# A change to a kernel

A Trainium2 kernel in raw Bass. Each change is traced through the code before it is run; then its result is given, and at the end why.

## The inputs

The reference program's inputs, by name, type and shape:

~~~text
L0_attn_x: float32 [2, 1024, 128]
L0_attn_Wq: float32 [128, 128]
L0_attn_bq: float32 [128]
L0_attn_Wk: float32 [128, 128]
L0_attn_bk: float32 [128]
L0_attn_Wv: float32 [128, 128]
L0_attn_bv: float32 [128]
L0_attn_Wo: float32 [128, 128]
L0_attn_bo: float32 [128]
L0_attn_attn_scale: float32 [1]
L0_ffn_gate_weight: float32 [32, 128]
L0_ffn_e_score_correction_bias: float32 [32]
L0_ffn_experts_gate_up: float32 [32, 128, 128]
L0_ffn_experts_down: float32 [32, 128, 64]
L0_ffn_shared_gate_w: float32 [128, 128]
L0_ffn_shared_up_w: float32 [128, 128]
L0_ffn_shared_down_w: float32 [128, 128]
~~~

## The kernel

This version passes the check below. Parts that the changes do not touch are left out, as marked.

~~~python
import concourse.bass as bass
from concourse import mybir
from concourse.alu_op_type import AluOpType as ALU
from contextlib import ExitStack
P = 128
B, T, C = 2, 1024, 128
HEADS, D = 16, 8
CHUNK = 64
E, I, TOP_K = 32, 64, 6
N_GROUP, TOPK_GROUP = 8, 4
ROUTE_SCALE = 2.5
EPS = 1e-5
BANK = 512
# ... lines 14 to 16 left out
KT = T // P
HG = 4
GPB = HEADS // HG
NG = B * GPB
STRIP = P // HG
NS = 3
NPAIR = E // 2
WIDE_G = N_GROUP + 8 - TOPK_GROUP
WIDE_E = E + 8 - TOP_K
NU = NPAIR + 1
ROWS_QK = 48
HALF_ROWS = 64
# ... lines 29 to 68 stand in the diff
        + [("out", 1, t) for t in range(QUAD)] + [("turn", 1, 0), ("x1T", 0, 0), ("proj", 1, 0), ("logit", 0, 0),
                                                  ("x1T", 1, 0), ("logit", 1, 0), ("comb", 0, 0), ("comb", 1, 0)])
COMB = TAIL.index(("comb", 0, 0))
TAIL_AT = dict(zip([*range(1, 15), 19, 21, 31, 32], range(len(TAIL))))
NORM_AT = (8, 15)
ROUTER_AT, ROUTER_SLICES = 22, 8
# ... lines 75 to 86 stand in the diff
    i = {"e": 0, "m": 0, "v": 0, "t": 0}
# ... lines 88 to 94 stand in the diff
            if start > until:
                return
            act_todo.remove((what, g, n, ready, cost))
# ... lines 98 to 132 stand in the diff
    while any(i[k] < len(s) for k, s in streams.items()):
        run_act(t)
        ready = [(f(), rank, k) for rank, (k, f, s) in enumerate(
            (("t", ready_t, tt), ("m", ready_m, mm), ("e", ready_e, ev), ("v", ready_v, vv))) if i[k] < len(s)]
        now = [c for c in ready if c[0] <= t]
        if not now and act_todo and min(c[0] for c in ready) > min(max(a[3], act) for a in act_todo):
            run_act(min(max(a[3], act) for a in act_todo))
            continue
        when, _, k = min(now, key=lambda c: c[1]) if now else min(ready)
        t = max(t, when)
        if k == "e":
            g, n = ev[i[k]]
            c, js = EXPU[n]
            cols = len(js) * QCOLS[c]
            t += cols / 2.4 + 60
# ... lines 148 to 165 stand in the diff
            if kind == "x1T":
                masks_before.append(sum(x_done.get((g, EXPS_UP_TO[c] - 1), 1e18) <= t - 1500
                                        for g in range(NG) for c in range(NB) if DIAGONAL[c]))
            t += {"proj": 900, "logit": 400, "comb": 250}.get(kind, 250)
            tail_ready = t + lag[kind]
            if kind == "proj":
                x1_ready = t + 3500
            if TAIL[i[k] + 1][0] == "x1T":
                tail_ready = max(tail_ready, x1_ready)
            if kind in ("turn", "x1T", "logit", "comb"):
                act_todo.append(("t", 0, i[k], t + hop, 500))
        else:
# ... lines 178 to 187 stand in the diff
    return pe_order, act_order, masks_before, t
def build(nc, a, out):
    f32, bf16, f32r = mybir.dt.float32, mybir.dt.bfloat16, mybir.dt.float32r
    ACT, AX = mybir.ActivationFunctionType, mybir.AxisListType
    ctx = ExitStack()
    with ctx:
        def sb(name, shape, dt):
            return ctx.enter_context(nc.sbuf_tensor(name, shape, dt))
        def sem(name):
            return ctx.enter_context(nc.semaphore(name))
        ident = sb("ident", [P, P], f32)
        ident_of = [sb(f"ident_of_{n}", [P, P], bf16) for n in range(2)]
        mask_of = [sb(f"mask_of_{n}", [P, P], bf16) for n in range(2)]
        wo = sb("wo", [P, C], f32)
        bq, bk, bqs = (sb(n, [P, 1], f32) for n in ("bq", "bk", "bqs"))
        scale = sb("scale", [P, 1], f32)
        ones = sb("ones", [1, P], f32)
# ... lines 205 to 211 stand in the diff
        Vg = sb("Vg", [P, 2, KT, HG, STRIP], f32)
        rows_q = sb("rows_q", [P, NS, PER_HALF * T], bf16)
# ... lines 214 to 222 stand in the diff
        mv = sb("mv", [P, NT, 2], f32)
        ve, half, rstd = (sb(n, [P, NT], f32) for n in ("ve", "half", "rstd"))
        csum, cs2 = sb("csum", [P, KT], f32), sb("cs2", [P, KT], f32)
        with ExitStack() as early:
            def first(name, shape, dt):
# ... lines 228 to 241 left out
        at = [0]
# ... lines 243 to 251 left out
        ps = ctx.enter_context(nc.psum_tensor("ps", [P, 8 * BANK], f32))
        def bank(n, cols=BANK, at=0):
            return ps[:, n * BANK + at:n * BANK + at + cols]
# ... lines 255 to 257 left out
        ones_set = sem("ones_set")
        mask_consts_loaded = sem("mask_consts_loaded")
        v_consts_loaded = sem("v_consts_loaded")
# ... lines 261 to 267 stand in the diff
        split_steps = sem("split_steps")
        parts_ready = sem("parts_ready")
        parts_stored = [sem("parts_stored_0"), sem("parts_stored_1")]
        v_projected = sem("v_projected")
        v_ready = sem("v_ready")
# ... lines 273 to 283 stand in the diff
        exps_ready = sem("exps_ready")
        values_ready = sem("values_ready")
        values_used = sem("values_used")
        output_copied = [sem("output_copied_0"), sem("output_copied_1")]
        unit_split_steps = sem("unit_split_steps")
# ... lines 289 to 320 left out
        scr = a["scratch"]
        def pairs(i):
            return i - (i + NU - 1) // NU
        def wait_read(eng, i):
            if i % NU:
                eng.wait_ge(gated_ready, pairs(i + 1))
# ... lines 327 to 339 stand in the diff
        STORE_AT = {at + 9: n for at, n in SUM_AT.items() if n < NC - 2}
        ROOT_AT = {NORM_AT[0] + 1: (2, 2 * QUAD), NORM_AT[1] + 1: (3, 3 * QUAD),
                   **{at + 2: (4 + n, QUAD * n) for at, n in SUM_AT.items()}, NC * NU: (7, 3 * QUAD)}
        def tail_bank(b, k):
            which = k % 2 if b == 0 else 1
            return tail_read[which], bank(6 + which)
# ... lines 346 to 349 left out
        def load_row_tensor(eng, g, which):
            b, r = g // GPB, slice((g % GPB) * STRIP, (g % GPB + 1) * STRIP)
            s, dst = g % NS, (rows_q, rows_k)[which]
            for half_ in range(2):
                js, at = slice(half_ * PER_HALF, (half_ + 1) * PER_HALF), half_ * HALF_ROWS
                part = scr[which, b, :, r, :].rearrange("h (d j) t -> h d j t", d=D)[:, :, js, :]
                part = part.rearrange("h d j t -> h d (j t)")
                if which == 0:
                    spans = ((0, 24, part), (24, 16, part[0:2]), (40, 8, part[0]))
                else:
                    spans = ((0, 24, part[0:1].to_broadcast([3, D, PER_HALF * T])),
                             (24, 16, part[1:2].to_broadcast([2, D, PER_HALF * T])), (40, 8, part[2]))
# ... lines 362 to 368 stand in the diff
        def _(sp):
            def load_chunk(n):
                sp.dma_start(xT[:, n * BANK:(n + 1) * BANK],
                             a["xT"][:, n * BANK:(n + 1) * BANK]).then_inc(xT_loaded[n], 16)
            load_chunk(0)
            sp.dma_start(wq[:, :], a["wqT"]).then_inc(wq_loaded, 16)
            sp.dma_start(bq[:, :], a["bq"]).then_inc(proj_loaded, 16)
            sp.dma_start(scale[:, :], a["attn_scale"].to_broadcast([P, 1])).then_inc(proj_loaded, 16)
            sp.dma_start(wk[:, :], a["wkT"]).then_inc(proj_loaded, 16)
            sp.dma_start(bk[:, :], a["bk"]).then_inc(proj_loaded, 16)
            for n in range(1, NC):
                load_chunk(n)
            for of, name in ((ident_of, "ident_bf16"), (mask_of, "mask_qk")):
                for n in range(2):
                    src = a[name][n * HALF_ROWS:(n + 1) * HALF_ROWS, :].unsqueeze(0)
                    sp.dma_start(of[n][:, :], src.to_broadcast([2, HALF_ROWS, P])).then_inc(mask_consts_loaded, 16)
            sp.dma_start(wv[:, :], a["wvT"]).then_inc(v_consts_loaded, 16)
            sp.dma_start(bvr[0:1, :], a["bv"]).then_inc(v_consts_loaded, 16)
            sp.dma_start(ident[:, :], a["ident"]).then_inc(v_consts_loaded, 16)
            def load_rows(g):
                if g == GPB:
                    sp.wait_ge(parts_stored[1], 16 * NC)
                load_row_tensor(sp, g, 0)
                load_row_tensor(sp, g, 1)
            for n in range(2 * NC):
                q_or_k, n4 = n % 2, n // 2
                sp.wait_ge(parts_ready, n + 1)
# ... lines 396 to 398 left out
                if n == NC - 1:
                    sp.wait_ge(parts_stored[0], 16 * NC)
                    sp.wait_ge(slot0_cleared, 2)
                    load_row_tensor(sp, 0, 0)
            sp.wait_ge(slots_cleared, 2 * (NS - 1))
            for g in range(1, NS):
                load_rows(g)
            sp.dma_start(x[:, :, :], a["x"].rearrange("(n p) c -> p n c", p=P)).then_inc(tail_consts_loaded, 16)
            sp.dma_start(wo[:, :], a["woT"]).then_inc(tail_consts_loaded, 16)
            sp.dma_start(bob[:, :], a["bo"].to_broadcast([P, C])).then_inc(tail_consts_loaded, 16)
# ... lines 409 to 425 stand in the diff
                             yy[:, n % 2, :, :]).then_inc(out_stored[n % 2], 16)
# ... lines 427 to 433 stand in the diff
                for _ in range(3):
                    if u < NU:
                        load_unit(u)
                        u += 1
            sp.wait_ge(exp_scores, NE * (NG - 2))
            for n in range(NC):
                sp.wait_ge(comb_stored[n], 16)
                for u in range(NPAIR):
# ... lines 442 to 444 left out
                    if p >= CB:
                        q = p - CB
                        sp.wait_ge(hidden_ready, q + q // NPAIR + 2)
                    for e in range(2):
                        sp.dma_start(comb_rows[e * I:(e + 1) * I, p % CB, :],
                                     a["weights"][2 * u + e:2 * u + e + 1, n * BANK:(n + 1) * BANK]
                                     .to_broadcast([I, BANK])).then_inc(comb_rows_loaded[p % CB], 16)
            store_output(NC - 2)
            store_output(NC - 1)
            for s in range(2):
                sp.wait_ge(out_stored[s], 16 * NC // 2)
        @block.gpsimd
        def _(pool):
# ... lines 458 to 466 left out
            def values(g):
                pool.wait_ge(v_ready, 2 * (g // GPB + 1))
                if g >= 2:
                    pool.wait_ge(values_used, NB * (g - 1))
                c0 = (g % GPB) * STRIP
                src = V[:, (g // GPB) * KT:(g // GPB + 1) * KT, c0:c0 + STRIP]
                pool.tensor_copy(Vg[:, g % 2, :, :, 0:D],
                                 src.rearrange("p k (j d) -> p k j d", d=D)).then_inc(values_ready, 1)
                pool.wait_ge(values_ready, g + 1)
            def mask(g, c):
                pool.wait_ge(exps_ready, NE * g + EXPS_UP_TO[c])
                at = QCOLS[c] - P
                v = probs[:, c % SLOTS, :, :]
                first_chunk = v[0:CHUNK, :, at:at + P].rearrange("p j (c t) -> p j c t", c=2)
                second_chunk = v[CHUNK:P, :, at + CHUNK:at + P]
                pool.affine_select(out=first_chunk, in_=first_chunk, compare_op=ALU.is_ge, fill=0.0, base=0,
                                   pattern=[[0, HG], [-2 * P, 2], [1, CHUNK]], channel_multiplier=-1).then_inc(squares_masked, 1)
                n = 2 * (NDIAG * g + DIAG_BEFORE[c])
                pool.wait_ge(squares_masked, n + 1)
                pool.affine_select(out=second_chunk, in_=second_chunk, compare_op=ALU.is_ge, fill=0.0, base=0,
# ... lines 487 to 496 stand in the diff
                pool.wait_ge(var_ready, n + 1)
                pool.tensor_tensor(rstd[:, at:at + k], ve[:, at:at + k], half[:, at:at + k],
                                   ALU.pow).then_inc(rstd_ready, 1)
                pool.wait_ge(rstd_ready, n + 1)
            values(0)
            pool.wait_ge(tail_consts_loaded, 16 * 5)
            pool.tensor_tensor(x[:, :, :], x[:, :, :], bob[:, :].unsqueeze(1).to_broadcast([P, NT, C]),
                               ALU.add).then_inc(x_biased, 1)
# ... lines 505 to 510 stand in the diff
                    mask(g, c)
                    done = DIAG_BEFORE[c] + 1
# ... lines 513 to 523 stand in the diff
        def _(act):
            act.wait_ge(proj_loaded, 64)
            act.activation(bqs[:, :], bq[:, :], ACT.Copy, scale=scale[:, 0:1]).then_inc(bq_scaled, 1)
            act.wait_ge(bq_scaled, 1)
            for n in range(2 * NC):
# ... lines 529 to 532 left out
                act.activation(q32[:, n % 2, :], bank(n % 2), ACT.Identity, **how).then_inc(proj_copied, 1)
                act.activation(parts[:, n, 0, :], bank(n % 2), ACT.Identity, **how).then_inc(proj_copied, 1)
# ... lines 535 to 537 left out
            for n in range(NC):
                act.wait_ge(v_projected, n + 1)
                act.copy(V[:, 4 * n:4 * n + 4, :], bank(n).rearrange("p (t c) -> p t c", c=C)).then_inc(v_ready, 1)
            def exponentials(g, n):
                c, js = EXPU[n]
                cols, per = QCOLS[c], len(js)
                act.wait_ge(exp_scores, NE * g + n + 1)
                if NB * g + c >= SLOTS:
                    act.wait_ge(values_used, NB * g + c - SLOTS + 1)
                src = ps[:, (n % 2) * 2 * BANK:(n % 2 + 1) * 2 * BANK].rearrange("p (h n) -> p h n", h=2)
                dst = probs[:, c % SLOTS, :, 0:cols].rearrange("p (h j) n -> p h j n", h=2)
                if per > 1:
                    src = src[:, :, 0:per * cols].rearrange("p h (j n) -> p h j n", j=per)
                else:
# ... lines 552 to 558 stand in the diff
                n, (o, src) = 2 * b + q, tail_bank(b, k)
                if kind == "turn":
                    act.wait_ge(out_by_channel, n + 1)
                    act.copy(attT[:, :], src).then_inc(o, 1)
                elif kind == "x1T":
                    act.wait_ge(x1_by_channel, n + 1)
                    if n == 0:
                        act.wait_ge(values_ready, NG)
                    act.copy(x1hi[:, n * BANK:(n + 1) * BANK], src).then_inc(x1_high, 1)
                elif kind == "logit":
# ... lines 569 to 571 left out
                    first, second = ex[:, 0:QUAD * E], ex[:, QUAD * E:]
                    if q == 0:
                        act.copy(first, src[:, 0:QUAD * E]).then_inc(o, 1)
                    else:
                        act.activation(second, src[:, 0:QUAD * E], ACT.Exp, scale=-1.0).then_inc(o, 1)
                        k0 = TAIL.index(("logit", 0, 0))
                        act.wait_ge(tail_bank(b, k0)[0], tail_count(b, k0))
                        act.activation(first, first, ACT.Exp, scale=-1.0).then_inc(first_exps, 1)
                elif kind == "comb":
                    act.wait_ge(comb_by_expert, n + 1)
                    cols = slice(n * BANK, (n + 1) * BANK)
                    act.copy(combT[:, cols], src[0:E, :]).then_inc(o, 1)
# ... lines 584 to 592 left out
            def expert_sum(n):
# ... lines 594 to 596 left out
                act.copy(moT[:, n % 2, :], bank(ACC)).then_inc(sum_copied, 1)
            for i in range(NC * NU + 1):
# ... lines 599 to 602 left out
                if i < NC * NU:
# ... lines 604 to 606 left out
                    act.activation(sg[:, i % 2, :], bank(i % 2), ACT.Silu).then_inc(silu_ready, 1)
# ... lines 608 to 611 left out
        def _(dve):
            dve.memset(ones[:, :], 1.0).then_inc(ones_set, 1)
            for at in (HALF_ROWS // 2, 3 * HALF_ROWS // 2):
                dve.memset(rows_k[at:at + HALF_ROWS // 2, 0, :].bitcast(f32), ONES).then_inc(slot0_cleared, 1)
            for n in range(2 * NC):
                s = n % 2
                dve.wait_ge(proj_copied, 2 * n + 2)
                dve.tensor_tensor(r32[:, s, :], q32[:, s, :], parts[:, n, 0, :], ALU.subtract).then_inc(split_steps, 1)
                dve.wait_ge(split_steps, 2 * n + 1)
                dve.tensor_copy(parts[:, n, 1, :], r32[:, s, :]).then_inc(split_steps, 1)
# ... lines 622 to 659 stand in the diff
            dve.tensor_tensor(gate_lo[:, :], gate_w[:, :], gate_hi[:, :], ALU.subtract).then_inc(gate_split, 1)
            dve.wait_ge(x_biased, 1)
# ... lines 662 to 665 left out
            def output(b, k):
                _, q, i = TAIL[k]
# ... lines 668 to 676 left out
                dve.tensor_tensor(att[:, i * C:(i + 1) * C].rearrange("p (h d) -> p h d", d=D), o[:, :, 0:D],
                                  rec[:, t % 2, :].unsqueeze(2).to_broadcast([P, HEADS, D]),
                                  ALU.mult).then_inc(done, 1)
            def residual(b, k):
# ... lines 681 to 683 left out
                dve.tensor_tensor(quad, src.rearrange("p (t c) -> p t c", c=C), quad, ALU.add).then_inc(done, 1)
# ... lines 685 to 701 left out
            def x1_low(b, k):
                n, (done, src) = 2 * b + TAIL[k][1], tail_bank(b, k)
                dve.wait_ge(x1_high, n + 1)
                cols = slice(n * BANK, (n + 1) * BANK)
                dve.tensor_tensor(x1lo[:, cols], src, x1hi[:, cols], ALU.subtract).then_inc(done, 1)
            sc3, sfc3 = (v.rearrange("p (t e) -> p t e", e=E) for v in (sc, sfc))
            per = E // N_GROUP
# ... lines 709 to 817 left out
            for i in range(NC * NU):
# ... lines 819 to 836 left out
                else:
                    dve.tensor_tensor(hh[:, i % 2, :], bank(2 + i % 2), sg[:, i % 2, :],
                                      ALU.mult).then_inc(hidden_ready, 1)
# ... lines 840 to 842 left out
        def _(pe):
# ... lines 844 to 854 left out
            def project_values(n):
# ... lines 856 to 859 left out
                for t in range(4):
                    tt = 4 * n + t
                    pe.matmul(bank(n, P, t * P), xT[:, tt * P:(tt + 1) * P], wv[:, :],
# ... lines 863 to 907 stand in the diff
                    pe.wait_ge(exps_ready, NE * g + n - 1)
                for a_, j in enumerate(js):
                    for half_ in range(2):
                        r = slice(half_ * HALF_ROWS, half_ * HALF_ROWS + K_EXP)
                        q0 = j * T + upper * BANK
                        mm = pe.matmul(bank((n % 2) * 2 + half_, cols, a_ * cols),
                                       rows_k[r, s, j * T + kt * P:j * T + (kt + 1) * P],
                                       rows_q[r, s, q0:q0 + cols],
                                       start=True, stop=True, tile_position=(half_ * HALF_ROWS, 0))
                mm.then_inc(exp_scores, 1)
            def values(g, c):
                (kt, upper), cols = BLOCKS[c], QCOLS[c]
# ... lines 920 to 942 stand in the diff
                    if q == 0 and i == 0:
                        for h in range(2):
                            pe.wait_ge(output_copied[h], GPB * (b + 1))
                    t = QUAD * q + i
                    for g in range(GPB):
                        mm = pe.transpose(dst[:, g * P:(g + 1) * P], oT[:, b * GPB + g, t * P:(t + 1) * P],
                                          ident[:, :])
                    mm.then_inc(out_by_token, 1)
                elif kind == "turn":
                    last = TAIL.index(("out", q, QUAD - 1))
                    wait_step(pe, b, last)
                    wait_step(pe, b, last - 1)
                    for t in range(QUAD):
                        mm = pe.transpose(dst[:, t * P:(t + 1) * P], att[:, t * C:(t + 1) * C], ident[:, :])
                    mm.then_inc(out_by_channel, 1)
                elif kind == "proj":
                    wait_step(pe, b, TAIL.index(("turn", q, 0)))
                    for t in range(QUAD):
                        mm = pe.matmul(dst[:, t * P:(t + 1) * P], attT[:, t * P:(t + 1) * P], wo[:, :],
                                       start=True, stop=True)
                    mm.then_inc(projected, 1)
                elif kind == "x1T":
                    pe.wait_ge(x1_normed, QUAD * (n + 1))
                    for t in range(QUAD):
                        mm = pe.transpose(dst[:, t * P:(t + 1) * P], x[:, QUAD * n + t, :], ident[:, :])
                    mm.then_inc(x1_by_channel, 1)
                elif kind == "logit":
                    wait_step(pe, b, TAIL.index(("x1T", q, 0)))
                    pe.wait_ge(gate_split, 2)
                    for t in range(QUAD):
                        cols = slice((QUAD * n + t) * P, (QUAD * n + t + 1) * P)
# ... lines 974 to 976 left out
                        mm = pe.matmul(o, x1lo[:, cols], gate_hi[:, :], start=False, stop=True)
                    mm.then_inc(logits_ready, 1)
                else:
                    pe.wait_ge(comb_ready, b + 1)
                    for t in range(QUAD):
                        mm = pe.transpose(dst[0:E, t * P:(t + 1) * P], comb3[:, QUAD * q + t, :], ident[:, :])
                    mm.then_inc(comb_by_expert, 1)
            def up(i):
                n, u = i // NU, i % NU
                cols = slice(n * BANK, (n + 1) * BANK)
                for half_, dst, ready in ((0, bank(i % 2), gates_ready), (1, bank(2 + i % 2), ups_ready)):
# ... lines 988 to 991 left out
                    w = slice(half_ * P, (half_ + 1) * P)
                    pe.matmul(dst, w_hi[:, u, w], x1hi[:, cols], start=True, stop=False)
                    pe.matmul(dst, w_hi[:, u, w], x1lo[:, cols], start=False, stop=False)
                    pe.matmul(dst, w_lo[:, u, w], x1hi[:, cols], start=False, stop=True).then_inc(ready, 1)
            for kind, g, n in pe_order:
# ... lines 997 to 1004 stand in the diff
                    if g == NG - 1 and i in (0, 1):
                        if i == 0:
                            pe.wait_ge(unit_split_steps, 2 * NU)
                            pe.wait_ge(exps_ready, NE * NG)
# ... lines 1009 to 1012 left out
            def down(i):
# ... lines 1014 to 1019 left out
                pe.matmul(bank(ACC), w_down[:, u, :], hh[:, i % 2, :], start=u == 0,
                          stop=u == NU - 1).then_inc(down_done, 1)
            def back(n):
# ... lines 1023 to 1027 left out
                for t in range(QUAD):
                    mm = pe.transpose(bank(BACK, P, t * P), moT[:, n % 2, t * P:(t + 1) * P], ident[:, :])
# ... lines 1030 to 1044 left out
def kernel(**inputs):
# ... lines 1046 to 1057 left out
    at = np.arange(P)
    qb, kb = (at // CHUNK * CHUNK)[:, None], (at // CHUNK * CHUNK)[None, :]
    masked = (qb >= kb) & (at[None, :] - at[:, None] - 2 * (kb - qb) >= 1)
# ... lines 1061 to 1080 left out
    a["scratch"] = nc.dram_tensor("scratch", (2, B, 3, C, T), mb.dt.bfloat16).ap()
# ... lines 1082 to 1086 left out
~~~

## The check

Each version is built for the chip and then run in the instruction-level simulator with its race detector on. The run must end, and the outputs must be finite and agree with the reference within bounds. A version can fail by a data race, a semaphore race, a deadlock, NaN or inf, wrong values, a read of memory that it has not written, or a refusal by the build. The simulator fills memory that was never written with NaN and refuses most reads of bytes that still belong to an earlier tile.

## Change 1, to the kernel above

~~~diff
--- before.py
+++ after.py
@@ -29,40 +29,53 @@
 K_EXP = ROWS_QK + 3
 PER_HALF = HG // 2
 ONES = float.fromhex("0x1.007f000000000p+0")
-def max_pairs():
-    pairs = []
-    for qt in range(KT - 1, -1, -1):
+PART_QT = ((3, 2, 1, 0), (6, 5, 4))
+PART_KEYS = HG * KT // 2
+def max_cells(part):
+    units = [[(j, q, P * qt if q == qt else P * q + BANK, P, b * 2 * P + j * P, q == qt)
+              for b, q in enumerate((qt, 3)) for j in range(2)] for qt in (KT - 1,) if part == 0]
+    for qt in PART_QT[part]:
         n = T - P * qt
         first, second = min(n, BANK), n - min(n, BANK)
-        if qt == KT - 1:
-            pairs.append([(j, q, P * qt if q == qt else P * q + BANK, P, b * 2 * P + j * P, q == qt)
-                          for b, q in enumerate((qt, 3)) for j in range(2)])
-            continue
         for k0, m in ((P * qt, first), (P * qt + BANK, second)):
             if m == 2 * P:
-                pairs.append([(j, qt, k0, m, j * m, k0 == P * qt) for j in range(2)])
+                units.append([(j, qt, k0, m, j * m, k0 == P * qt) for j in range(2)])
             elif m > P:
-                pairs += [[(j, qt, k0, m, 0, k0 == P * qt)] for j in range(2)]
-    return pairs
+                units += [[(j, qt, k0, m, 0, k0 == P * qt)] for j in range(2)]
+    return units
+def max_entries():
+    entries, waiting = [], []
+    for g in range(NG):
+        for part in range(2):
+            units = [("unit", g, part, cells, half_) for cells in max_cells(part) for half_ in range(2)]
+            entries += units[0:TOP_AFTER] + waiting + units[TOP_AFTER:]
+            waiting = [("top", g, part, None, None)]
+    return entries + waiting
+TOP_AFTER = 2
+MAX_RING = 3
+ENTRIES = max_entries()
+NM = sum(2 * len(max_cells(part)) for part in range(2))
+READS_THROUGH, TOPS_THROUGH = ([sum(e[0] == kind for e in ENTRIES[:k + 1]) for k in range(len(ENTRIES))]
+                               for kind in ("unit", "top"))
+FIRST_OF = {e[1]: k for k, e in reversed(list(enumerate(ENTRIES))) if e[0] == "unit"}
+LAST_OF = {(e[1], e[2]): k for k, e in enumerate(ENTRIES) if e[0] == "unit"}
 def blocks():
-    return [(kt, 1) for kt in range(KT - 1, KT // 2 - 1, -1)] + [(kt, 0) for kt in range(KT - 1, -1, -1)]
+    return [(kt, 0) for kt in range(KT - 1, -1, -1)] + [(kt, 1) for kt in range(KT - 1, KT // 2 - 1, -1)]
 BLOCKS = blocks()
 NB = len(BLOCKS)
-UPPER = KT // 2
+LOWER = KT
 QCOLS = [P * (kt + 1) - BANK if h else min(BANK, P * (kt + 1)) for kt, h in BLOCKS]
-DIAGONAL = [kt // UPPER == h for kt, h in BLOCKS]
+DIAGONAL = [kt // (KT // 2) == h for kt, h in BLOCKS]
 NDIAG = sum(DIAGONAL)
 DIAG_BEFORE = [sum(DIAGONAL[:c]) for c in range(NB)]
 SLOTS = 4
 def exp_units():
     return [(c, js) for c, m in enumerate(QCOLS) for js in (((0, 1),) if 2 * m <= BANK else ((0,), (1,)))]
-MAXP, EXPU = max_pairs(), exp_units()
-NP = len(MAXP)
-NM = 2 * NP
+EXPU = exp_units()
 NE = len(EXPU)
 EXPS_UP_TO = [sum(u[0] <= c for u in EXPU) for c in range(NB)]
-MAX_RING = 3
-V_AFTER = {3: 0, 7: 1, 11: 2, 15: 3}
+V_AFTER = {8: 0, 14: 1, 20: 2, 26: 3}
+RAW_SLOTS = 6
 QUAD = 4
 CB = 4
 TAIL = ([("out", 0, t) for t in range(QUAD)] + [("turn", 0, 0), ("proj", 0, 0)]
@@ -75,12 +88,12 @@
 LAST = -3e38
 def attention_order():
     ev = [(g, n) for g in range(NG) for n in range(NE)]
-    mm = [(g, n) for g in range(NG) for n in range(NP + 1)]
+    mm = [(0, k) for k in range(len(ENTRIES))]
     vv = [(g, n) for g in range(NG) for n in range(NB)]
-    hop, rows_latency, load = 240, 7000, 7500
+    hop, rows_latency, load = 240, 6500, 7500
     LEAD = 1.5
-    t = act = dve = tail_ready = 0.0
-    e_done, x_done, m_first, m_done, v_done = {}, {}, {}, {}, {}
+    t = act = dve = pool = tail_ready = 0.0
+    e_done, x_done, m_done, v_done, top_done, masked = {}, {}, {}, {}, {}, {}
     copied = {(-1, 0): 0.0, (-1, 1): 0.0}
     act_todo, pe_order, act_order, masks_before = [], [], [], []
     tt = [(0, n) for n in range(COMB)]
@@ -88,7 +101,7 @@
     lag = {"out": 800, "turn": 900, "proj": 1100, "x1T": 1500, "logit": 700, "comb": 0}
     streams = {"e": ev, "m": mm, "v": vv, "t": tt}
     def run_act(until):
-        nonlocal act
+        nonlocal act, pool
         while act_todo:
             what, g, n, ready, cost = min(act_todo, key=lambda a: max(a[3], act))
             start = max(ready, act)
@@ -98,35 +111,42 @@
             act = start + cost
             act_order.append((what, g, n))
             {"x": x_done, "c": copied, "t": {}}[what][g, n] = act + hop
-    def block_before(g, c, n):
-        c += NB * g - n
-        return c // NB, c % NB
+            if what == "x":
+                c = EXPU[n][0]
+                if DIAGONAL[c] and n == EXPS_UP_TO[c] - 1:
+                    pool = max(pool, act + hop) + 1250
+                    masked[g, c] = pool + hop
+                    if c == NB - 1:
+                        pool += 4000
     def ready_e():
         k = i["e"]
         g, n = ev[k]
-        out = max(m_done.get((g, NP), 1e18) + rows_latency, x_done.get(ev[k - 2], 1e18) if k >= 2 else 0)
-        last = block_before(g, EXPU[n][0], SLOTS)
-        if last[0] >= 0:
-            out = max(out, v_done.get(last, 1e18) - 300)
+        c = EXPU[n][0]
+        out = max(top_done.get((g, BLOCKS[c][1]), 1e18) + rows_latency, x_done.get(ev[k - 2], 1e18) if k >= 2 else 0)
+        last = NB * g + c - SLOTS
+        if last >= 0:
+            out = max(out, v_done.get((last // NB, last % NB), 1e18) - 300)
         return out
     def ready_m():
         k = i["m"]
-        g, n = mm[k]
-        if k / (NP + 1) - i["e"] / NE > LEAD and i["e"] < len(ev):
+        kind, g, part, _, _ = ENTRIES[k]
+        if k / (NM + 2) - i["e"] / NE > LEAD and i["e"] < len(ev):
             return 1e18
-        out = m_first.get(mm[k - 1], 1e18) if k >= 1 else 0
-        if n == NP:
-            out = max(out, m_done[g, n - 1] + 2 * hop)
+        out = m_done.get(k - MAX_RING, 0)
+        if kind == "top":
+            out = max(out, m_done[LAST_OF[g, part]] + 200 + hop)
         if g >= NS:
             out = max(out, e_done.get((g - NS, NE - 1), 1e18) + load)
         return out
     def ready_v():
         g, c = vv[i["v"]]
-        out = x_done.get((g, EXPS_UP_TO[c] - 1), 1e18) + (1200 if DIAGONAL[c] else 0)
+        out = x_done.get((g, EXPS_UP_TO[c] - 1), 1e18)
+        if DIAGONAL[c]:
+            out = max(out, masked.get((g, c), 1e18))
         if c == 0:
-            out = max(out, copied.get((g - 1, 0), 1e18))
-        elif c == UPPER:
-            out = max(out, copied.get((g, 1), 1e18))
+            out = max(out, copied.get((g - 1, 1), 1e18))
+        elif c == LOWER:
+            out = max(out, copied.get((g, 0), 1e18))
         return out
     def ready_t():
         return tail_ready if i["m"] == len(mm) else 1e18
@@ -148,18 +168,19 @@
             e_done[g, n] = t
             act_todo.append(("x", g, n, t + hop, 2 * cols / 1.2 + 150))
         elif k == "m":
-            g, n = mm[i[k]]
-            if n < NP:
-                cols = sum(cell[3] for cell in MAXP[n])
-                t += (cols + 192 * sum(cell[5] for cell in MAXP[n])) / 2.4 + 60
+            n = i[k]
+            kind, g, part, cells, _ = ENTRIES[n]
+            if kind == "unit":
+                cols = sum(cell[3] for cell in cells)
+                t += (cols + 192 * sum(cell[5] for cell in cells)) / 2.4 + 30
                 dve = max(dve, t + hop) + cols / 0.96 + 130
-                m_first[g, n] = dve
-                dve += cols / 0.96 + 130
+                m_done[n] = dve
+                if n == LAST_OF[g, part]:
+                    dve += 150
             else:
                 t += P / 2.4 + 60
                 dve = max(dve, t + hop) + 1000
-                m_first[g, n] = dve
-            m_done[g, n] = dve
+                m_done[n] = top_done[g, part] = dve
             tail_ready = dve
         elif k == "t":
             kind, q, _ = TAIL[i[k]]
@@ -178,10 +199,10 @@
             g, c = vv[i[k]]
             t += 4 * QCOLS[c] / 2.4 + 140
             v_done[g, c] = t
-            if c == UPPER - 1:
+            if c == LOWER - 1:
+                act_todo.append(("c", g, 0, t + hop, 590))
+            elif c == NB - 1:
                 act_todo.append(("c", g, 1, t + hop, 590))
-            elif c == NB - 1:
-                act_todo.append(("c", g, 0, t + hop, 590))
         pe_order.append((k, *streams[k][i[k]]))
         i[k] += 1
     run_act(1e18)
@@ -205,7 +226,7 @@
         bob, ebias = sb("bob", [P, C], f32), sb("ebias", [P, E], f32)
         gate_w = sb("gate_w", [P, E], f32)
         gate_hi, gate_lo = sb("gate_hi", [P, E], f32r), sb("gate_lo", [P, E], f32r)
-        w_raw = sb("w_raw", [P, 2, 2 * P], f32)
+        w_raw = sb("w_raw", [P, RAW_SLOTS, 2 * P], f32)
         w_hi, w_lo = (sb(n, [P, NU, 2 * P], f32r) for n in ("w_hi", "w_lo"))
         w_down = sb("w_down", [P, NU, P], f32)
         x = sb("x", [P, NT, C], f32)
@@ -214,9 +235,9 @@
         rows_k = sb("rows_k", [P, NS, PER_HALF * T], bf16)
         comb_rows = sb("comb_rows", [P, CB, BANK], f32)
         combT = sb("combT", [E, NTOK], f32)
-        mx = sb("mx", [P, 80], f32)
-        mh = sb("mh", [HG * KT, 3, P], bf16)
-        mr = sb("mr", [HG * KT, P], f32)
+        mx = sb("mx", [P, 4 * PART_KEYS], f32)
+        mh = sb("mh", [PART_KEYS, 2, 3, P], bf16)
+        mr = sb("mr", [PART_KEYS, 2, P], f32)
         oT = sb("oT", [P, NG, T], f32)
         rec = sb("rec", [P, 2, HEADS], f32)
         stats = sb("stats", [P, NT, 6], f32)
@@ -261,7 +282,7 @@
         tail_consts_loaded = sem("tail_consts_loaded")
         comb_stored = [sem(f"comb_stored_{n}") for n in range(NC)]
         comb_rows_loaded = [sem(f"comb_rows_loaded_{n}") for n in range(CB)]
-        unit_loaded = [sem("unit_loaded_0"), sem("unit_loaded_1")]
+        unit_loaded = [sem(f"unit_loaded_{n}") for n in range(RAW_SLOTS)]
         bq_scaled = sem("bq_scaled")
         proj_done = sem("proj_done")
         proj_copied = sem("proj_copied")
@@ -273,11 +294,12 @@
         slot0_cleared = sem("slot0_cleared")
         slots_cleared = sem("slots_cleared")
         rows_loaded = [sem(f"rows_loaded_{n}") for n in range(NS)]
-        max_rows_loaded = [sem(f"max_rows_loaded_{n}") for n in range(NS)]
+        max_rows_loaded = [[sem(f"max_rows_loaded_{part}_{n}") for n in range(NS)] for part in range(2)]
         max_scores = sem("max_scores")
         tops_ready = sem("tops_ready")
         max_read = sem("max_read")
         max_joined = sem("max_joined")
+        max_stored = sem("max_stored")
         max_split_steps = sem("max_split_steps")
         max_split = sem("max_split")
         exp_scores = sem("exp_scores")
@@ -327,13 +349,17 @@
             else:
                 eng.wait_ge(hidden_ready, i + 1)
         MAX_BANK = 5
-        TOP = MAX_BANK + NM % MAX_RING
         VALUES = 4
-        def max_bank(n):
-            return MAX_BANK + n % MAX_RING
-        mx0 = mx[:, 0:HG * KT].rearrange("p (j q) -> p j q", q=KT)
-        mx1 = mx[:, HG * KT:2 * HG * KT].rearrange("p (j q) -> p j q", q=KT)
-        PACKED = HG * KT - 4
+        def max_bank(k):
+            return MAX_BANK + k % MAX_RING
+        def maxima_of(plane):
+            of = mx[:, plane * PART_KEYS:(plane + 1) * PART_KEYS]
+            return of, of.rearrange("p (j q) -> p j q", q=KT // 2)
+        def wait_max_bank(pe, k):
+            if ENTRIES[k][0] == "unit":
+                pe.wait_ge(max_read, READS_THROUGH[k])
+            else:
+                pe.wait_ge(max_split_steps, 3 * TOPS_THROUGH[k] - 1)
         ACC, BACK = 6, 7
         BACK_AT = {34: 0, 39: 1, 55: 2}
         SUM_AT = {at + 2: n for at, n in BACK_AT.items()}
@@ -362,7 +388,7 @@
                 for row, n, src in spans:
                     eng.dma_start(dst[at + row:at + row + n, s, :], src).then_inc(rows_loaded[s], 16)
         ROWS_ALL = 12 * 16
-        MAX_ROWS_ALL = 6 * 16
+        MAX_ROWS_ALL = 2 * 16
         pe_order, act_order, masks_before, _ = attention_order()
         block = ctx.enter_context(nc.Block())
         @block.sync
@@ -409,17 +435,23 @@
             sp.dma_start(gate_w[:, :], a["gateT"]).then_inc(tail_consts_loaded, 16)
             sp.dma_start(ebias[:, :], a["ebias"].to_broadcast([P, E])).then_inc(tail_consts_loaded, 16)
             def load_unit(u):
-                if u >= 2:
-                    sp.wait_ge(unit_split_steps, 2 * (u - 1))
-                sp.dma_start(w_raw[:, u % 2, :], a["unitT"][:, u, 0:2 * P]).then_inc(unit_loaded[u % 2], 16)
-            def store_max(g):
+                if u >= RAW_SLOTS:
+                    sp.wait_ge(unit_split_steps, 2 * (u - RAW_SLOTS + 1))
+                sp.dma_start(w_raw[:, u % RAW_SLOTS, :],
+                             a["unitT"][:, u, 0:2 * P]).then_inc(unit_loaded[u % RAW_SLOTS], 16)
+            def store_max(g, part):
                 s = g % NS
-                sp.wait_ge(max_split, g + 1)
+                sp.wait_ge(max_split, 2 * g + part + 1)
+                r0 = g % GPB * STRIP + 2 * part
+                region = scr[0, g // GPB, :, r0:r0 + 2, :]
+                sp.dma_start(region.rearrange("h c (q p) -> (c q) h p", p=P), mh[:, part, :, :]).then_inc(max_stored, 16)
+                sp.wait_ge(max_stored, 16 * (2 * g + part + 1))
                 for half_ in range(2):
-                    of = slice(half_ * PER_HALF * KT, (half_ + 1) * PER_HALF * KT)
-                    for h in range(3):
-                        row = half_ * HALF_ROWS + ROWS_QK + h
-                        sp.dma_start(rows_q[row:row + 1, s, :], mh[of, h, :]).then_inc(max_rows_loaded[s], 16)
+                    row = half_ * HALF_ROWS + ROWS_QK
+                    to = rows_q[row:row + 3, s, :].rearrange("h (j t) -> h j t", j=PER_HALF)
+                    sp.dma_start(to[:, :, part * BANK:(part + 1) * BANK],
+                                 region[:, half_, :].rearrange("h (j t) -> h j t", j=PER_HALF)
+                                 ).then_inc(max_rows_loaded[part][s], 16)
             def store_output(n):
                 sp.wait_ge(y_ready, QUAD * (n + 1))
                 sp.dma_start(out[n * BANK:(n + 1) * BANK, :].rearrange("(t p) c -> p t c", p=P),
@@ -427,7 +459,8 @@
             u = 0
             sp.dma_start(w_down[:, :, :], a["unitT"][:, :, 2 * P:3 * P]).then_inc(downs_loaded, 16)
             for g in range(NG):
-                store_max(g)
+                store_max(g, 0)
+                store_max(g, 1)
                 if 1 <= g <= NG - NS:
                     sp.wait_ge(exp_scores, NE * g)
                     load_rows(g + NS - 1)
@@ -487,10 +520,10 @@
                                    pattern=[[0, HG], [1, CHUNK]], channel_multiplier=-1).then_inc(squares_masked, 1)
                 pool.wait_ge(squares_masked, n + 2)
             def split_unit(u):
-                pool.wait_ge(unit_loaded[u % 2], 16 * (u // 2 + 1))
-                pool.tensor_copy(w_hi[:, u, :], w_raw[:, u % 2, :]).then_inc(unit_split_steps, 1)
+                pool.wait_ge(unit_loaded[u % RAW_SLOTS], 16 * (u // RAW_SLOTS + 1))
+                pool.tensor_copy(w_hi[:, u, :], w_raw[:, u % RAW_SLOTS, :]).then_inc(unit_split_steps, 1)
                 pool.wait_ge(unit_split_steps, 2 * u + 1)
-                pool.tensor_tensor(w_lo[:, u, :], w_raw[:, u % 2, :], w_hi[:, u, :],
+                pool.tensor_tensor(w_lo[:, u, :], w_raw[:, u % RAW_SLOTS, :], w_hi[:, u, :],
                                    ALU.subtract).then_inc(unit_split_steps, 1)
                 pool.wait_ge(unit_split_steps, 2 * u + 2)
             def root(n, at, k):
@@ -505,6 +538,12 @@
             pool.wait_ge(x_biased, 1)
             u = 0
             for g in range(NG):
+                if g + 1 < NG:
+                    values(g + 1)
+                for _ in range(3):
+                    if g >= 1 and u < NU:
+                        split_unit(u)
+                        u += 1
                 for c in range(NB):
                     if not DIAGONAL[c]:
                         continue
@@ -513,11 +552,6 @@
                     for q in range(2):
                         if NDIAG * g + done == masks_before[q]:
                             root(q, q * QUAD, QUAD)
-                    if done == 2 and g + 1 < NG:
-                        values(g + 1)
-                    if done in (2, 3, 4) and u < NU:
-                        split_unit(u)
-                        u += 1
             for n, at_ in ROOT_AT.values():
                 root(n, at_, QUAD)
         @block.scalar
@@ -552,7 +586,7 @@
                     src, dst = src[:, :, 0:cols], dst[:, :, js[0], :]
                 act.activation(dst, src, ACT.Exp).then_inc(exps_ready, 1)
             def copy_output(g, h):
-                act.wait_ge(values_used, NB * g + (UPPER if h else NB))
+                act.wait_ge(values_used, NB * g + (NB if h else LOWER))
                 act.copy(oT[:, g, h * BANK:(h + 1) * BANK], bank(VALUES)).then_inc(output_copied[h], 1)
             def tail_step(b, k):
                 kind, q, _ = TAIL[k]
@@ -622,38 +656,43 @@
                 dve.wait_ge(split_steps, 2 * n + 2)
                 dve.tensor_tensor(parts[:, n, 2, :], r32[:, s, :], parts[:, n, 1, :],
                                   ALU.subtract).then_inc(parts_ready, 1)
-            def maxima(g):
-                for n in range(NM):
-                    half_, cells = n % 2, MAXP[n // 2]
-                    (j, qt, _, m, _, first), per = cells[0], len(cells)
-                    j += half_ * PER_HALF
-                    dve.wait_ge(max_scores, NP * g + n // 2 + 1)
-                    src = bank(max_bank(n), per * m).rearrange("p (j m) -> p j m", j=per)
-                    if per == 4:
-                        at = KT * j + qt
-                        src = src.rearrange("p (b j) m -> p b j m", b=2)
-                        dst = mx[:, at:at + 2 * PACKED].rearrange("p (b n) -> p b n", b=2)[:, :, 0:2 * KT:KT]
-                    else:
-                        dst = (mx0 if first else mx1)[:, j:j + per, qt]
-                    dve.tensor_reduce(dst, src, AX.X, ALU.max).then_inc(max_read, 1)
-                wide = KT - BANK // P
-                dve.wait_ge(max_read, NM * (g + 1))
-                dve.tensor_tensor(mx0[:, :, 0:wide], mx0[:, :, 0:wide], mx1[:, :, 0:wide],
-                                  ALU.max).then_inc(max_joined, 1)
+            def reduce(k):
+                _, g, part, cells, half_ = ENTRIES[k]
+                (j, qt, _, m, _, first), per = cells[0], len(cells)
+                j += half_ * PER_HALF
+                dve.wait_ge(max_scores, READS_THROUGH[k])
+                src = bank(max_bank(k), per * m).rearrange("p (j m) -> p j m", j=per)
+                if per == 4:
+                    at = PART_KEYS + KT // 2 * j + qt % (KT // 2)
+                    src = src.rearrange("p (b j) m -> p b j m", b=2)
+                    dst = mx[:, at:at + 2 * PART_KEYS].rearrange("p (b n) -> p b n", b=2)[:, :, 0:KT:KT // 2]
+                else:
+                    dst = maxima_of(part if first else 2)[1][:, j:j + per, qt % (KT // 2)]
+                dve.tensor_reduce(dst, src, AX.X, ALU.max).then_inc(max_read, 1)
+                if part == 0 and k == LAST_OF[g, 0]:
+                    dve.wait_ge(max_read, READS_THROUGH[k])
+                    dve.tensor_tensor(maxima_of(0)[0], maxima_of(0)[0], maxima_of(2)[0],
+                                      ALU.max).then_inc(max_joined, 1)
+            def split_top(k):
+                _, g, part, _, _ = ENTRIES[k]
                 if g >= 1:
-                    dve.wait_ge(max_rows_loaded[(g - 1) % NS], MAX_ROWS_ALL * ((g - 1) // NS + 1))
-                top = bank(TOP, P)[0:HG * KT, :]
-                dve.wait_ge(tops_ready, g + 1)
-                dve.tensor_scalar(mh[:, 0, :], top, -1.0, None, ALU.mult).then_inc(max_split_steps, 1)
-                dve.wait_ge(max_split_steps, 3 * g + 1)
-                dve.scalar_tensor_tensor(mr[:, :], top, -1.0, mh[:, 0, :], ALU.mult,
+                    dve.wait_ge(max_rows_loaded[part][(g - 1) % NS], MAX_ROWS_ALL * ((g - 1) // NS + 1))
+                top, n = bank(max_bank(k), P)[0:PART_KEYS, :], 3 * (2 * g + part)
+                dve.wait_ge(tops_ready, 2 * g + part + 1)
+                dve.tensor_scalar(mh[:, part, 0, :], top, -1.0, None, ALU.mult).then_inc(max_split_steps, 1)
+                dve.wait_ge(max_split_steps, n + 1)
+                dve.scalar_tensor_tensor(mr[:, part, :], top, -1.0, mh[:, part, 0, :], ALU.mult,
                                          ALU.subtract).then_inc(max_split_steps, 1)
-                dve.wait_ge(max_split_steps, 3 * g + 2)
-                dve.tensor_copy(mh[:, 1, :], mr[:, :]).then_inc(max_split_steps, 1)
-                dve.wait_ge(max_split_steps, 3 * g + 3)
-                dve.tensor_tensor(mh[:, 2, :], mr[:, :], mh[:, 1, :], ALU.subtract).then_inc(max_split, 1)
-            for g in range(NG):
-                maxima(g)
+                dve.wait_ge(max_split_steps, n + 2)
+                dve.tensor_copy(mh[:, part, 1, :], mr[:, part, :]).then_inc(max_split_steps, 1)
+                dve.wait_ge(max_split_steps, n + 3)
+                dve.tensor_tensor(mh[:, part, 2, :], mr[:, part, :], mh[:, part, 1, :],
+                                  ALU.subtract).then_inc(max_split, 1)
+            for k in range(len(ENTRIES)):
+                if ENTRIES[k][0] == "unit":
+                    reduce(k)
+                else:
+                    split_top(k)
             dve.wait_ge(tail_consts_loaded, 16 * 5)
             dve.tensor_copy(gate_hi[:, :], gate_w[:, :]).then_inc(gate_split, 1)
             dve.wait_ge(gate_split, 1)
@@ -863,45 +902,40 @@
                               start=True, stop=False)
                     mm = pe.matmul(bank(n, P, t * P), ones[0:1, :], bvr[0:1, :], start=False, stop=True)
                 mm.then_inc(v_projected, 1)
-            def max_pair(g, n):
+            def max_entry(k):
+                kind, g, part, cells, half_ = ENTRIES[k]
                 s = g % NS
-                if n == 0:
+                if k >= MAX_RING:
+                    wait_max_bank(pe, k - MAX_RING)
+                if kind == "top":
+                    if part == 0:
+                        pe.wait_ge(max_joined, g + 1)
+                    else:
+                        pe.wait_ge(max_read, READS_THROUGH[LAST_OF[g, part]])
+                    pe.transpose(bank(max_bank(k), P)[0:PART_KEYS, :], maxima_of(part)[0],
+                                 ident[:, :]).then_inc(tops_ready, 1)
+                    return
+                if k == FIRST_OF[g]:
                     pe.wait_ge(rows_loaded[s], ROWS_ALL * (g // NS + 1))
                     if g == 0:
                         pe.wait_ge(mask_consts_loaded, 16 * 4)
-                if n == NP:
-                    pe.wait_ge(max_joined, g + 1)
-                    pe.transpose(bank(TOP, P)[0:HG * KT, :], mx[:, 0:HG * KT], ident[:, :]).then_inc(tops_ready, 1)
-                    return
-                if n >= 1:
-                    pe.wait_ge(max_read, NM * g + 2 * n - 1)
-                elif g >= 1:
-                    pe.wait_ge(max_read, NM * g)
-                if n == 1 and g >= 1:
-                    pe.wait_ge(max_split_steps, 3 * g - 1)
-                for j, qt, k0, m, at, first in MAXP[n]:
-                    for half_ in range(2):
-                        r0 = half_ * HALF_ROWS
-                        q = rows_q[r0:r0 + ROWS_QK, s, j * T + qt * P:j * T + (qt + 1) * P]
-                        mm = pe.matmul(bank(max_bank(2 * n + half_), m, at), q,
-                                       rows_k[r0:r0 + ROWS_QK, s, j * T + k0:j * T + k0 + m],
-                                       start=True, stop=not first, tile_position=(r0, 0))
-                    if not first:
-                        continue
-                    for piece in range(2):
-                        cols = P if piece else CHUNK
-                        for half_ in range(2):
-                            r = slice(half_ * HALF_ROWS, (half_ + 1) * HALF_ROWS)
-                            mm = pe.matmul(bank(max_bank(2 * n + half_), cols, at), ident_of[piece][r, :],
-                                           mask_of[piece][r, 0:cols], start=False, stop=piece == 1,
-                                           tile_position=(half_ * HALF_ROWS, 0))
+                r0 = half_ * HALF_ROWS
+                for j, qt, k0, m, at, first in cells:
+                    q = rows_q[r0:r0 + ROWS_QK, s, j * T + qt * P:j * T + (qt + 1) * P]
+                    mm = pe.matmul(bank(max_bank(k), m, at), q,
+                                   rows_k[r0:r0 + ROWS_QK, s, j * T + k0:j * T + k0 + m],
+                                   start=True, stop=not first, tile_position=(r0, 0))
+                    for piece, cols in ((0, CHUNK), (1, P)) if first else ():
+                        mm = pe.matmul(bank(max_bank(k), cols, at), ident_of[piece][r0:r0 + HALF_ROWS, :],
+                                       mask_of[piece][r0:r0 + HALF_ROWS, 0:cols], start=False, stop=piece == 1,
+                                       tile_position=(r0, 0))
                 mm.then_inc(max_scores, 1)
             def exp_unit(g, n):
                 s = g % NS
                 c, js = EXPU[n]
                 (kt, upper), cols = BLOCKS[c], QCOLS[c]
-                if n == 0:
-                    pe.wait_ge(max_rows_loaded[s], MAX_ROWS_ALL * (g // NS + 1))
+                if n == 0 or c == LOWER and n == EXPS_UP_TO[c - 1]:
+                    pe.wait_ge(max_rows_loaded[upper][s], MAX_ROWS_ALL * (g // NS + 1))
                 if g == 0 and n < 2:
                     pe.wait_ge(v_ready, 2 * n + 2)
                 if NE * g + n >= 2:
@@ -920,23 +954,24 @@
                 if c == 0:
                     pe.wait_ge(values_ready, g + 1)
                     if g >= 1:
-                        pe.wait_ge(output_copied[0], g)
-                elif c == UPPER:
-                    pe.wait_ge(output_copied[1], g + 1)
+                        pe.wait_ge(output_copied[1], g)
+                elif c == LOWER:
+                    pe.wait_ge(output_copied[0], g + 1)
                 pe.wait_ge(exps_ready, NE * g + EXPS_UP_TO[c])
                 if DIAGONAL[c]:
                     pe.wait_ge(squares_masked, 2 * (NDIAG * g + DIAG_BEFORE[c] + 1))
                 for j in range(HG):
                     mm = pe.matmul(bank(VALUES, cols)[STRIP * j:STRIP * (j + 1), :],
                                    Vg[:, g % 2, kt, j, :], probs[:, c % SLOTS, j, 0:cols],
-                                   start=c in (0, UPPER), stop=c in (UPPER - 1, NB - 1),
+                                   start=c in (0, LOWER), stop=c in (LOWER - 1, NB - 1),
                                    tile_position=(0, STRIP * j), skip_group_check=True)
                 mm.then_inc(values_used, 1)
             def tail_step(b, k):
                 kind, q, i = TAIL[k]
                 n, (done, dst) = 2 * b + q, tail_bank(b, k)
                 if b == 0 and k < 2:
-                    pe.wait_ge(*((max_read, NM * NG) if k == 0 else (max_split_steps, 3 * NG - 1)))
+                    pe.wait_ge(max_read, NM * NG)
+                    pe.wait_ge(max_split_steps, 6 * NG - 1)
                 else:
                     pe.wait_ge(done, tail_count(b, k) - 1)
                 if kind == "out":
@@ -997,8 +1032,8 @@
                 if kind == "e":
                     exp_unit(g, n)
                 elif kind == "m":
-                    max_pair(g, n)
-                    if g == 0 and n in V_AFTER:
+                    max_entry(n)
+                    if n in V_AFTER:
                         project_values(V_AFTER[n])
                 elif kind == "v":
                     i = n - (NB - 3)
~~~

### Trace

1. Hunks in order.
- Constants: `max_pairs` becomes `max_cells(part)` and `ENTRIES`; `PART_KEYS` = 16; `BLOCKS` puts lower-query blocks first; `LOWER` = 8; new `V_AFTER`; `RAW_SLOTS` = 6.
- `attention_order` (four hunks): the "m" stream runs over `ENTRIES`; new readiness model; copy order swapped.
- `w_raw` gets 6 slots; `mx` [128,64], `mh` [16,2,3,128], `mr` [16,2,128].
- Semaphores: six `unit_loaded`, `max_rows_loaded[part][s]`, new `max_stored`.
- `max_bank(k)` = 5 + k%3, `wait_max_bank`; `MAX_ROWS_ALL` = 32.
- SP: `load_unit` slots; `store_max(g, part)` goes through `scr`, twice per group.
- Pool: `values(g+1)` and `split_unit` move to the top of the group.
- ACT: `copy_output` count.
- DVE: `reduce`, `split_top`.
- PE: `max_entry`, waits in `exp_unit`, `values`, `tail_step`, and the `V_AFTER` hook.

2. Counts. Part 0 has the packed unit, then qt=3: 2 units (the 128-column rest sits in the packed unit), qt=2: 2+1, qt=1: 2+2, qt=0: 2+2; 14 units, 28 with halves. Part 1 has qt=6: 1, qt=5: 2, qt=4: 2; 5 units, 10 with halves. NM = 38. For g=0: k=0..27 are part 0, 28 and 29 part 1, 30 is top(0,0), 31..38 part 1, 39 and 40 belong to g=1, and 41 is top(0,1). `V_AFTER` keys 8..26 all fall in g=0, so dropping `g == 0` changes nothing. The final counts are 304 for `max_read` and 48 for `max_split_steps`; the tail waits 304 and 47, both reachable.

3. Bank ring. Entry k waits for the reader of k−3. For top k=30 the wait by k=33 is `3*1-1` = 2, the `scalar_tensor_tensor`, which is the last read of `top`. Tops come in the order (0,0), (0,1), (1,0), matching `n = 3*(2g+part)`. Both halves now use separate entries, so separate banks. Inside the packed unit each cell finishes its mask matmuls before the next `start=True`, so no open sum loses its bits.

4. Layout of `mx`. The packed unit with half 1 has j=2, at = 16+8+3 = 27, slice 27:59, within 64. b=0 lands in plane 1 at q=3 (qt=7), b=1 in plane 2 at q=3 (the rest of qt=3). Plane 0 gets all four q, plane 1 gets q=3 plus 2,1,0, plane 2 gets all four. The join reads only written columns.

5. Does the packed reduce of group g+1 overwrite plane 1 before top(g,1) transposes it? The packed unit belongs to `part == 0` but writes at `PART_KEYS + ...`, the qt=7 column of plane 1. `entries += units[0:TOP_AFTER] + waiting + ...` places top(0,1) at k=41, after k=39 and 40, which are exactly the packed unit of g=1, halves 0 and 1.
- Writer: the DVE `tensor_reduce` of k=39 writes `mx` columns 19 and 23 (and 35, 39). It waits only `max_scores >= READS_THROUGH[39]` = 39.
- Reader: the PE transpose of k=41 reads `maxima_of(1)[0]`, columns 16:32. Its waits are `wait_max_bank(pe, 38)`, giving `max_read >= 38`, and `READS_THROUGH[LAST_OF[0,1]]` = 38.
- The reduce of k=39 raises `max_read` to 39. The transpose does not wait for it, and the reduce does not wait for `tops_ready`. `split_top(41)` comes after both reduces on DVE, too late to guard them.
The write and the read of columns 19, 23, 27 and 31 are unordered. A later PE wait on `exps_ready` or similar comes from ACT and carries no order from DVE's reduce 39. This is a data race, first at g=0→1 and again at each group boundary up to 6→7. If the write wins, group 0 gets group 1's qt=7 maxima.

6. The mirror case, top(g,0) at k=30. It reads plane 0 after `max_joined`. Entries 28 and 29 (qt=6, part 1) write plane 1 only. The next plane-0 write is k=42, whose matmuls wait `max_split_steps` through k=33's ring wait, which follows that transpose. This side closes.

7. What comes before k=39: `store_max(0,0)`. r0 = 0, so `region` is `scr[0,0,:,0:2,:]`, shape [3,2,1024]. `"(c q) h p"` merges c (stride 1024) with q (stride 128, count 8) into 16 rows, matching `mh[:, part]` [16,3,128]. Row j*4+q gives c = half, and within c the order (j, q, p) matches `"h (j t)"` with t = 512. The write overlays bytes that `load_row_tensor(.,0,0)` read. Order: `max_split` ← `tops_ready` ← `max_joined` ← `max_scores` ← PE's `rows_loaded[0] >= 192`. The read-back waits `max_stored` at 16, 32, and so on, with one DMA in flight. For g=3, part 1, r0 = 98, inside strip 96:128.

8. Read-back into `rows_q` rows 48..50 and 112..114. Max matmuls read rows r0:r0+48 only. Exp matmuls of the lower blocks read columns j*T+0..511 after `max_rows_loaded[0]`, the upper ones wait at c=8 on `max_rows_loaded[1]`; two DMAs give 32. Slot reuse at g=3: `load_rows(3)` waited `exp_scores >= NE`, earlier on SP. `mh` reuse waits the previous group's read-back, which followed `max_stored`.

9. Blocks. QCOLS = 512×5, 384, 256, 128, then 512, 384, 256, 128. The first block of each accumulation is full width with `start`. `copy_output` h=0 waits NB·g+8 and h=1 waits NB·g+12; `values` waits `output_copied[0] >= g+1` at c=8 and `output_copied[1] >= g` at c=0, consistent with both.

10. Pool and units. `values(g+1)` waits `values_used >= NB*g`, which needs only masks already issued. SP loads units 3g..3g+2 in trip g; unit 6 waits 2 steps, from split 0 at Pool's g=1, which needs units loaded in SP's trip 0. Pool reaches 17 units by g=6. No cycle shows. `w_raw` grows 4 KiB per partition; the total cannot be formed, since lines 228 to 251 are left out. The lines of `project_values` that wait for banks are left out as well.

11. Weighing. The `scr` round trip, ring and semaphore counts close on printed lines. The unordered pair of step 5 exists on every schedule and appears at k=39..41, early in attention, before any output. Wrong values would follow only later and may be hidden, since a shifted maximum cancels in the softmax. The forecast is a data race on `mx` plane 1 between DVE's packed reduce and PE's transpose.

Verdict before the run: it fails with a data race (chance of passing: 6 in 100).

### Result

The version failed with a data race.

~~~text
RaceCondition: Single-core race (core 0)
READ(mx) without proper synchronization with prior op WRITE(mx) which is DVE instruction #71, but this READ is only synchronized with DVE instructions through #70.
Prior Instruction I-1927 : DVE TensorReduce wait:S[max_scores]>=39 out=[dt.float32@mx_set+19:[[64, 128], [16, 2], [4, 2]]] in=[dt.float32@ps_set+2560:[[4096, 128], [128, 4], [1, 128]]] op=AluOpType.max axis=AxisListType.X  update:S[max_read]++1
Current Instruction I-3667 :  PE Matmult wait:S[max_read]>=38 out=[dt.float32@ps_set+3584:[[4096, 16], [1, 128]]] in=[dt.float32@ident_set:[[128, 128], [1, 128]], dt.float32@mx_set+16:[[64, 128], [1, 16]]] start_tensor_calc=True stop_tensor_calc=True is_transpose=True tile_size=(128, 32) tile_position=(0, 0)  update:S[tops_ready]++1
~~~

## Trying a fix

Step 5 found this fault. The prior op is its packed reduce at k=39, a write from `mx` column 19 under `max_scores` 39; the current one is the transpose at k=41, reading from column 16 under `max_read` 38. The reduce must wait for the earlier group's top.

~~~diff
--- before.py
+++ after.py
@@ -662,4 +662,6 @@
                 j += half_ * PER_HALF
                 dve.wait_ge(max_scores, READS_THROUGH[k])
+                if per == 4 and g >= 1:
+                    dve.wait_ge(tops_ready, 2 * g)
                 src = bank(max_bank(k), per * m).rearrange("p (j m) -> p j m", j=per)
                 if per == 4:
~~~

Top (g-1, 1) is the transpose numbered 2g, so both packed reduces now follow its read of plane 1. Deadlock is the new risk: entry 41 needs only `max_read` 38, and entries 39 and 40 need the readers of 36 and 37, so PE can reach the transpose. No space is added. A second fault on left-out lines or in the scratch round trip stays possible, but the printed counts close. Chance of passing: 80 in 100.

The patched version passed the check.

The run confirms the order at the check; the patched version was not run on a chip. The patch cures the fault: the reduces of entries 39 and 40 now follow the read by entry 41. It gives up the overlap of those two reduces with the deferred transpose, while their matmuls still run ahead. At entry 40 the wait repeats entry 39's, and plane 2 is held back without need.

## Why change 1 failed

The rule: engines synchronise only through semaphores (the Trainium skill, "Trainium Architecture — The Big Picture"). Before the change, `dve.wait_ge(tops_ready, g + 1)` stood ahead of the next group's reduces in DVE's order. The change puts the next group's two packed reduces ahead of that wait, so on a chip the failing version's transpose can take group 1's maxima; the shift cancels in the softmax unless `Exp` overflows or underflows (not run).

The trace in hindsight. The trace's forecast was right, and step 5 decided it. The fault's repeat at later group boundaries follows from `max_entries` but was not shown by a message. One false count: step 1 says "`attention_order` (four hunks)"; five hunks touch it. Step 10 left the space total and the bank waits of `project_values` open because their lines are left out; the build succeeded, which settles space, and the patched version keeps those lines and passes, which settles the waits for the simulator. Step 11's remark that a shifted maximum may hide wrong values was not run. No second fault showed.

To carry over. When a group's final read of a shared buffer is deferred behind the first work items of the next group, list the exact columns those items write, including a packed item that writes into another part's plane. Check that a semaphore places each such write after the deferred read.
